# A change to a kernel

A Trainium2 kernel in Tile for eight cores. Each change is traced through the code before it is run; then its result is given, and at the end why.

## The inputs

From the reference program:

~~~python
kernel_name = 'mk_prb_d1_jaxref_r8_58dbd1'
~~~

The reference program's inputs, by name, type and shape, before any split over the cores:

~~~text
L0_attn_x: bfloat16 [16, 512, 128]
L0_attn_ln_g: bfloat16 [128]
L0_attn_ln_b: bfloat16 [128]
L0_attn_Wq: bfloat16 [128, 128]
L0_attn_bq: bfloat16 [128]
L0_attn_Wk: bfloat16 [128, 128]
L0_attn_bk: bfloat16 [128]
L0_attn_Wv: bfloat16 [128, 128]
L0_attn_bv: bfloat16 [128]
L0_ffn_router_w: bfloat16 [8, 128]
L0_ffn_expert_bias: bfloat16 [8]
L0_ffn_w1: bfloat16 [8, 256, 128]
L0_ffn_w3: bfloat16 [8, 256, 128]
L0_ffn_w2: bfloat16 [8, 128, 256]
L0_ffn_sw1: bfloat16 [2, 256, 128]
L0_ffn_sw3: bfloat16 [2, 256, 128]
L0_ffn_sw2: bfloat16 [2, 128, 256]
~~~

## The kernel

This version passes the check below.

~~~python
import ml_dtypes
import numpy as np
from concourse import mybir
import concourse.bass as bass
F32 = mybir.dt.float32
BF = mybir.dt.bfloat16
I32 = mybir.dt.int32
U32 = mybir.dt.uint32
AF = mybir.ActivationFunctionType
ALU = mybir.AluOpType
AX = mybir.AxisListType
EPS = 1e-5
SHIFT = 60.0
SAFE_BOUND = 132.0
NT = 23
def input_shard_spec():
    return {"L0_attn_x": (("core_a", "core_b", "hbm"), None, None)}
def _consts():
    p = np.arange(128)
    ident = np.eye(128)
    blockones = (p[:, None] // 8 == np.arange(16)[None, :]).astype(np.float64)
    sel = np.zeros((128, 64))
    for j in range(4):
        for c in range(9):
            sel[32 * j + c, 16 * j + c] = 1.0
    before = (p[:, None] < p[None, :]).astype(np.float64)
    bfc = np.concatenate([ident, blockones, sel, before], axis=1).astype(ml_dtypes.bfloat16)
    mk = (p[:, None] % 32 // 8 == np.arange(4)[None, :]).astype(np.float32)
    h = np.arange(16)
    spare_row = 32 * (h // 4) + 8 * ((h % 4 + 1) % 4)
    place = np.zeros((128, 4, 128))
    spare = np.zeros((128, 4))
    for i in h:
        place[i, i % 4, spare_row[i]] = 1.0
        spare[spare_row[i], i % 4] = 1.0
    bfc = np.concatenate([bfc, place.reshape(128, 512).astype(ml_dtypes.bfloat16)], axis=1)
    iota = np.tile(np.arange(8, dtype=np.float32)[None, :], (128, 1))
    e = np.arange(8)
    before8 = np.tile((e[None, :] < e[:, None]).astype(np.float32).reshape(1, 64), (128, 1))
    iota24 = np.tile(np.arange(24, dtype=np.float32)[None, :], (128, 1))
    fc = np.concatenate(
        [mk, iota, np.eye(128), spare, 1.0 - spare, before8, iota24], axis=1
    ).astype(np.float32)
    return bfc, fc
def kernel(tc, ins, outs):
    nc = tc.nc
    out = outs[0]
    x = ins["L0_attn_x"]
    bfc_np, fc_np = _consts()
    bfc_d = nc.inline_tensor(bfc_np, name="bf_consts")
    fc_d = nc.inline_tensor(fc_np, name="f_consts")
    xs_d = nc.dram_tensor("xs_dram", [128 * NT, 128], BF)
    y_d = nc.dram_tensor("y_dram", [128 * NT, 128], F32)
    with tc.sbuf_pool(name="sb", bufs=1) as sb, tc.sbuf_pool(name="work", bufs=2) as wk, tc.sbuf_pool(
        name="pp", bufs=16
    ) as pp, tc.psum_pool(name="psS", bufs=3) as psS, tc.psum_pool(name="psB", bufs=1) as psB:
        x_sb = sb.tile([128, 2, 4, 128], BF, name="x_sb")
        for b in range(2):
            nc.sync.dma_start(out=x_sb[:, b], in_=x[b].rearrange("(p j) d -> p j d", p=128))
        bfc = sb.tile([128, 848], BF, name="bfc")
        nc.scalar.dma_start(out=bfc[:, 0:208], in_=bfc_d[:, 0:208])
        fc = sb.tile([128, 236], F32, name="fc")
        ident, blk, sel = bfc[:, 0:128], bfc[:, 128:144], bfc[:, 144:208]
        before = bfc[:, 208:336]
        before8, iota24 = fc[:, 148:212], fc[:, 212:236]
        place = bfc[:, 336:848].rearrange("p (g m) -> p g m", g=4)
        spare, kept = fc[:, 140:144], fc[:, 144:148]
        kmask, iota8, identf = fc[:, 0:4], fc[:, 4:12], fc[:, 12:140]
        w1s = sb.tile([128, 4, 128], BF, name="w1s")
        w3s = sb.tile([128, 4, 128], BF, name="w3s")
        w2s = sb.tile([128, 2, 2, 128], BF, name="w2s")
        wcat = sb.tile([128, 3, 16, 128], BF, name="wcat")
        gg = sb.tile([128, 6, 2, 512], BF, name="gg")
        w2r = gg[:, 0:2].rearrange("p g a t -> p (g a t)").rearrange("p (a e d) -> p a e d", a=2, d=128)
        wt = sb.tile([128, 6, 4, 3, 2, 128], BF, name="wt")
        wts = [wt[:, g] for g in range(6)]
        xrT = sb.tile([128, 2, 512], BF, name="xrT")
        wqkv = sb.tile([128, 3, 128], BF, name="wqkv")
        def tload(dst, src):
            nc.sync.dma_start(out=dst, in_=src, transpose=True)
        tload(w1s[:].rearrange("p t h -> p (t h)"), ins["L0_ffn_sw1"].rearrange("e h d -> (e h) d"))
        for i, n in enumerate(("L0_attn_Wq", "L0_attn_Wk", "L0_attn_Wv")):
            nc.sync.dma_start(out=wqkv[:, i], in_=ins[n][:, :])
        tload(xrT[:].rearrange("p b t -> p (b t)"), x.rearrange("b t d -> (b t) d"))
        nc.sync.dma_start(out=fc[:], in_=fc_d[:, :])
        nc.sync.dma_start(out=bfc[:, 208:336], in_=bfc_d[:, 208:336])
        def late_loads():
            tload(wcat[:, 0].rearrange("p t h -> p (t h)"), ins["L0_ffn_w1"].rearrange("e h d -> (e h) d"))
            tload(wcat[:, 1].rearrange("p t h -> p (t h)"), ins["L0_ffn_w3"].rearrange("e h d -> (e h) d"))
            tload(w2r.rearrange("p a e d -> p a (e d)"), ins["L0_ffn_w2"].rearrange("e d h -> (e d) h"))
            for a in range(2):
                nc.sync.dma_start(out=wcat[:, 2].rearrange("p (e a) d -> p a e d", a=2)[:, a], in_=w2r[:, a])
            nc.sync.dma_start(out=bfc[:, 336:848], in_=bfc_d[:, 336:848])
        def small_loads():
            tload(w3s[:].rearrange("p t h -> p (t h)"), ins["L0_ffn_sw3"].rearrange("e h d -> (e h) d"))
            tload(w2s[:].rearrange("p a e d -> p a (e d)"), ins["L0_ffn_sw2"].rearrange("e d h -> (e d) h"))
        vecs = sb.tile([128, 3], BF, name="vecs")
        for i, n in enumerate(("L0_attn_ln_g", "L0_attn_ln_b", "L0_attn_bq")):
            nc.gpsimd.dma_start(out=vecs[:, i : i + 1], in_=ins[n][:].rearrange("(p o) -> p o", o=1))
        bv = sb.tile([128, 128], BF, name="bv")
        nc.gpsimd.dma_start(
            out=bv[:], in_=ins["L0_attn_bv"][:].rearrange("(o p) -> o p", o=1).to_broadcast([128, 128])
        )
        rw_n = sb.tile([8, 128], BF, name="rw_n")
        nc.gpsimd.dma_start(out=rw_n[:], in_=ins["L0_ffn_router_w"][:, :])
        eb = sb.tile([128, 8], BF, name="eb")
        nc.gpsimd.dma_start(
            out=eb[:], in_=ins["L0_ffn_expert_bias"][:].rearrange("(o p) -> o p", o=1).to_broadcast([128, 8])
        )
        epsc = sb.tile([128, 1], F32, name="epsc")
        nc.vector.memset(epsc[:, 0:1], EPS)
        onesb = sb.tile([128, 128], BF, name="onesb")
        nc.vector.memset(onesb[:], 1.0)
        kg = sb.tile([128, 4, 2, 512], BF, name="kg")
        vp = sb.tile([128, 2, 4, 16, 32], BF, name="vp")
        def clear_v(b, eng):
            eng.memset(vp[:, b].rearrange("p k h c -> p (k h c)").bitcast(F32), 0.0)
            eng.memset(vp[:, b, :, :, 8:9], 1.0)
        clear_v(0, nc.vector)
        warm = sb.tile([128, 2], F32, name="warm")
        nc.scalar.activation(warm[:, 0:1], epsc[:, 0:1], AF.Sqrt)
        bc = lambda ap, sh: ap.to_broadcast(sh)
        mv = sb.tile([128, 2, 4, 2], F32, name="mv")
        rs = sb.tile([128, 2, 2, 4], F32, name="rs")
        xn = sb.tile([128, 2, 4, 128], BF, name="xn")
        xb = sb.tile([128, 2, 4, 128], BF, name="xb")
        xnT = sb.tile([128, 2, 512], BF, name="xnT")
        xaT = sb.tile([128, 2, 512], BF, name="xaT")
        sts = sb.tile([128, 2, 4, 6], F32, name="sts")
        def stat(b, j):
            nc.vector.bn_stats(sts[:, b, j], x_sb[:, b, j])
        def aggr(b, j):
            nc.vector.bn_aggr(mv[:, b, j], sts[:, b, j])
        ve = sb.tile([128, 2, 2, 4], F32, name="ve")
        mhalf = sb.tile([128, 8], F32, name="mhalf")
        nc.vector.memset(mhalf[:], -0.5)
        def var_eps(b, kind):
            if kind:
                nc.vector.tensor_scalar(ve[:, b, 1], mv[:, b, :, 1], 1.0 + EPS, EPS * EPS, ALU.mult, ALU.add)
            else:
                nc.vector.tensor_scalar(ve[:, b, 0], mv[:, b, :, 1], EPS, None, ALU.add)
        def rstd_pow(out_, in_):
            nc.gpsimd.tensor_tensor(out_, in_, mhalf[:, 0 : in_.shape[1]], ALU.pow)
        nmr = sb.tile([128, 3, 4], F32, name="nmr")
        def norm_rows(b, kind, js=range(4)):
            dst = (xn, xb)[kind]
            for j in js:
                rstd = rs[:, b, kind, j : j + 1]
                if b == 0 and kind:
                    nc.vector.tensor_scalar(
                        dst[:, b, j], x_sb[:, b, j], mv[:, b, j, 0:1], rstd, ALU.subtract, ALU.mult
                    )
                else:
                    nc.gpsimd.tensor_scalar(
                        dst[:, b, j], x_sb[:, b, j], rstd, nmr[:, kind if b else 2, j : j + 1], ALU.mult, ALU.add
                    )
        tps = {}
        def norm_t(b, kind, tag):
            tp = tps[b, kind] = bank(tag, BF, "tp")
            for j in range(4):
                nc.tensor.transpose(tp[:, j * 128 : j * 128 + 128], (xn, xb)[kind][:, b, j], ident)
        def norm_evac(b, kind):
            if kind == 0:
                nc.vector.tensor_copy(xnT[:, b], tps[b, 0][:])
            else:
                nc.vector.tensor_scalar(xaT[:, b], tps[b, 1][:], vecs[:, 0:1], vecs[:, 1:2], ALU.mult, ALU.add)
        def bank(tag, dtype=F32, name="bk"):
            return (psS if tag == "S" else psB).tile([128, 512], dtype, name=name, tag=tag)
        ggs = sb.tile([128, 2, 4, 512], BF, name="ggs")
        def shared_h1(b, pair):
            hp = psS.tile([128, 2, 512], F32, name="hp", tag="S")
            u = 2 * pair
            for i in range(2):
                nc.tensor.matmul(hp[:, i], lhsT=w1s[:, u + i], rhs=xnT[:, b], start=True, stop=True)
            nc.scalar.activation(ggs[:, b, u : u + 2], hp[:], AF.Silu)
        def shared_h3(b, u, tag):
            h3 = bank(tag, name="h3")
            nc.tensor.matmul(h3[:], lhsT=w3s[:, u], rhs=xnT[:, b], start=True, stop=True)
            nc.vector.tensor_tensor(ggs[:, b, u], h3[:], ggs[:, b, u], ALU.mult)
        base = sb.tile([128, 2, 4, 128], F32, name="base")
        def shared_w2(b, tag, qts=range(4)):
            fp = bank(tag, name="fp")
            for qt in qts:
                for u in range(4):
                    nc.tensor.matmul(
                        fp[:, qt * 128 : qt * 128 + 128],
                        lhsT=ggs[:, b, u, qt * 128 : qt * 128 + 128],
                        rhs=w2s[:, u % 2, u // 2],
                        start=(u == 0),
                        stop=(u == 3),
                    )
            bv_ = base[:, b, qts.start : qts.stop].rearrange("p q d -> p (q d)")
            xv = (base if b else x_sb)[:, b, qts.start : qts.stop].rearrange("p q d -> p (q d)")
            nc.vector.tensor_tensor(bv_, fp[:, 128 * qts.start : 128 * qts.stop], xv, ALU.add)
        s_u = sb.tile([128, 2, 8], U32, name="s_u")
        wch = sb.tile([128, 2, 8], F32, name="wch")
        ek = sb.tile([1, 24], I32, name="ek")
        xgT = sb.tile([128, 6, 4, 128], BF, name="xgT")
        ysb = sb.tile([128, 2, 512], F32, name="ysb")
        yg = wcat[:, 0:2].rearrange("p m u d -> p (m u d)").bitcast(F32).rearrange("p (t c d) -> p t c d", t=8, c=2)
        def tiles(g):
            return range(4 * g, min(4 * g + 4, NT))
        def blank():
            nc.sync.dma_start(
                out=xs_d[:, :].rearrange("(p a) d -> p (a d)", p=128),
                in_=vp[:].rearrange("p b k h c -> p (b k h c)")[:, 0 : 128 * NT],
            )
        sent = []
        def dispatch(t):
            for c in range(2):
                i = nc.gpsimd.indirect_dma_start(
                    out=xs_d[:, :],
                    out_offset=bass.IndirectOffsetOnAxis(ap=s_u[:, c, t : t + 1], axis=0),
                    in_=xn[:, t // 4, t % 4],
                    in_offset=None,
                )
                for o in sent:
                    tc.declare_no_dep(i.ins, o.ins, reason="every (token, choice) has a slot of its own")
                sent.append(i)
        def fetch(ks, engine=mybir.EngineType.SP):
            queue = nc.sync if engine == mybir.EngineType.SP else nc.gpsimd
            for k in ks:
                v = nc.values_load(
                    ek[0:1, k : k + 1],
                    engines=[engine],
                    min_val=0,
                    max_val=14,
                    skip_runtime_bounds_check_because="clamped to 7 and doubled when computed",
                )
                queue.dma_start(out=wt[:, k // 4, k % 4], in_=wcat[:, :, bass.ds(v, 2)])
        def turn(g0, g1):
            a0, a1 = 4 * g0, min(4 * g1, NT)
            nc.sync.dma_start(
                out=xgT[:, g0:g1].rearrange("p g a s -> p (g a s)")[:, 0 : 128 * (a1 - a0)],
                in_=xs_d[128 * a0 : 128 * a1, :],
                transpose=True,
            )
        def routed_h1(g):
            hp = psS.tile([128, 2, 512], F32, name="hp", tag="S")
            w = 128 * len(tiles(g))
            for h in range(2):
                for i, k in enumerate(tiles(g)):
                    nc.tensor.matmul(
                        hp[:, h, 128 * i : 128 * i + 128],
                        lhsT=wts[g][:, i, 0, h],
                        rhs=xgT[:, g, i],
                        start=True,
                        stop=True,
                    )
            nc.scalar.activation(gg[:, g, :, 0:w], hp[:, :, 0:w], AF.Silu)
        def routed_h3(g, h, tag):
            h3 = bank(tag, name="h3")
            w = 128 * len(tiles(g))
            for i, k in enumerate(tiles(g)):
                nc.tensor.matmul(
                    h3[:, 128 * i : 128 * i + 128], lhsT=wts[g][:, i, 1, h], rhs=xgT[:, g, i], start=True, stop=True
                )
            nc.vector.tensor_tensor(gg[:, g, h, 0:w], h3[:, 0:w], gg[:, g, h, 0:w], ALU.mult)
        def routed_w2(g, tag):
            yp = bank(tag, name="y")
            n = len(tiles(g))
            for i, k in enumerate(tiles(g)):
                for h in range(2):
                    nc.tensor.matmul(
                        yp[:, 128 * i : 128 * i + 128],
                        lhsT=gg[:, g, h, 128 * i : 128 * i + 128],
                        rhs=wts[g][:, i, 2, h],
                        start=(h == 0),
                        stop=(h == 1),
                    )
            ys = ysb[:, g % 2]
            nc.vector.tensor_copy(ys[:, 0 : 128 * n], yp[:, 0 : 128 * n])
            nc.sync.dma_start(
                out=y_d[512 * g : 512 * g + 128 * n, :].rearrange("(a p) d -> p a d", p=128),
                in_=ys[:, 0 : 128 * n].rearrange("p (a d) -> p a d", d=128),
            )
        def collect(t):
            for c in range(2):
                nc.gpsimd.indirect_dma_start(
                    out=yg[:, t, c],
                    out_offset=None,
                    in_=y_d[:, :],
                    in_offset=bass.IndirectOffsetOnAxis(ap=s_u[:, c, t : t + 1], axis=0),
                )
        def combine(t):
            for c in range(2):
                bt = base[:, t // 4, t % 4]
                prev = x_sb[:, 1, t % 4] if t >= 4 and c == 0 else bt
                nc.vector.scalar_tensor_tensor(bt, yg[:, t, c], wch[:, c, t : t + 1], prev, ALU.mult, ALU.add)
        qT = sb.tile([128, 2, 512], BF, name="qT")
        qx = sb.tile([128, 3, 2, 512], BF, name="qx")
        kT = sb.tile([128, 2, 512], BF, name="kT")
        kc = sb.tile([128, 2, 512], BF, name="kc")
        nkb = sb.tile([128, 2], F32, name="nkb")
        def QG(g, b, cols, r):
            return qT[r, b, cols] if g == 0 else qx[r, g - 1, b, cols]
        ps = {}
        bqs = sb.tile([128, 1], F32, name="bqs")
        def q_part(b, tag):
            pq = bank(tag, name="pq")
            nc.tensor.matmul(pq[:], lhsT=wqkv[:, 0], rhs=xaT[:, b], start=True, stop=True)
            ps["q", b] = pq
        def q_evac(b):
            if b == 0:
                nc.scalar.activation(qT[:, b], ps["q", b][:], AF.Identity, bias=bqs[:], scale=8.0**-0.5)
            else:
                nc.vector.tensor_scalar(qT[:, b], ps["q", b][:], vecs[:, 2:3], 8.0**-0.5, ALU.add, ALU.mult)
        def q_copies(b):
            nc.sync.dma_start(out=qx[:, 0, b], in_=qT[:, b])
            nc.sync.dma_start(out=qx[:, 1:3, b], in_=qT[:, b].unsqueeze(1).to_broadcast([128, 2, 512]))
        def k_part(b, tag):
            pk = bank(tag, name="pk")
            nc.tensor.matmul(pk[:], lhsT=wqkv[:, 1], rhs=xaT[:, b], start=True, stop=True)
            ps["k", b] = pk
        def k_evac(b):
            nc.vector.tensor_scalar(
                kT[:, b], ps["k", b][:], 1.0, 0.0, ALU.mult, ALU.add, accum_out=nkb[:, b : b + 1]
            )
            nc.vector.tensor_scalar(nkb[:, b : b + 1], nkb[:, b : b + 1], -1.0 / 512, None, ALU.mult)
        def k_centre(b):
            eng = nc.vector
            eng.tensor_scalar(kc[:, b], kT[:, b], 1.0, nkb[:, b : b + 1], ALU.mult, ALU.add)
        def k_mask(b, gs, parts=(slice(0, 512),)):
            for g in gs:
                if b or g == 0:
                    for cols in parts:
                        nc.vector.tensor_scalar(
                            kg[:, g, b, cols], kT[:, b, cols], nkb[:, b : b + 1], kmask[:, g : g + 1], ALU.add, ALU.mult
                        )
                else:
                    nc.gpsimd.tensor_scalar(kg[:, g, b], kc[:, b], kmask[:, g : g + 1], 0.0, ALU.mult, ALU.add)
        def v_part(b, tag):
            pv = psB.tile([128, 4, 128], F32, name="pv", tag=tag)
            for kt in range(4):
                nc.tensor.matmul(
                    pv[:, kt], lhsT=xaT[:, b, kt * 128 : kt * 128 + 128], rhs=wqkv[:, 2], start=True, stop=True
                )
            ps["v", b] = pv
        def v_evac(b):
            nc.vector.tensor_tensor(
                vp[:, b, :, :, 0:8],
                ps["v", b][:].rearrange("p k (h d) -> p k h d", d=8),
                bc(bv[:].rearrange("p (h d) -> p h d", d=8).unsqueeze(1), [128, 4, 16, 8]),
                ALU.add,
            )
        rt = {}
        def router_a(tag):
            rp = bank(tag, BF, "rp")
            nc.tensor.transpose(rp[:, 0:8], rw_n[:], ident[0:8, 0:8])
            rt["rwT"] = sb.tile([128, 8], BF, name="rwT")
            nc.vector.tensor_copy(rt["rwT"][:], rp[:, 0:8])
        def router_mm(tag):
            rwT = rt["rwT"]
            lp = rt["lp"] = psB.tile([128, 9, 8], F32, name="lp", tag=tag)
            for t in range(8):
                lhs = xrT[:, t // 4].rearrange("d (p j) -> d j p", j=4)[:, t % 4]
                nc.tensor.matmul(lp[:, t], lhsT=lhs, rhs=rwT[:], start=True, stop=True)
            nc.tensor.matmul(lp[:, 8], lhsT=onesb[:], rhs=rwT[:], start=True, stop=True)
        def router_steps():
            lp = rt["lp"]
            S = [128, 8, 8]
            ls = sb.tile([128, 9, 8], F32, name="ls")
            nc.vector.tensor_copy(ls[:], lp[:])
            yield
            lg = sb.tile(S, F32, name="lg")
            t1 = sb.tile(S, F32, name="t1")
            mu = mv[:].rearrange("p b j s -> p (b j) s")[:, :, 0:1]
            nc.vector.tensor_tensor(t1[:], bc(mu, S), bc(ls[:, 8:9], S), ALU.mult)
            yield
            nc.vector.tensor_tensor(lg[:], ls[:, 0:8], t1[:], ALU.subtract)
            yield
            nc.vector.tensor_tensor(
                lg[:].rearrange("p (b j) e -> p b j e", b=2),
                lg[:].rearrange("p (b j) e -> p b j e", b=2),
                bc(rs[:, :, 0].unsqueeze(3), [128, 2, 4, 8]),
                ALU.mult,
            )
            yield
            nc.vector.tensor_tensor(lg[:], lg[:], bc(eb[:].unsqueeze(1), S), ALU.add)
            yield
            mx = sb.tile(S, F32, name="mx")
            ix = sb.tile(S, U32, name="ix")
            for t in range(8):
                nc.vector.max(mx[:, t], lg[:, t])
            yield
            df = rt["df"] = sb.tile([128, 8], F32, name="df")
            nc.vector.tensor_tensor(df[:], mx[:, :, 0], mx[:, :, 1], ALU.subtract)
            for t in range(8):
                nc.vector.max_index(ix[:, t], mx[:, t], lg[:, t])
            yield
            oh = sb.tile([128, 2, 8, 8], F32, name="oh")
            iota = iota8.unsqueeze(1)
            nc.vector.tensor_tensor(oh[:, 0], bc(iota, S), bc(ix[:, :, 0:1], S), ALU.is_equal)
            nc.vector.tensor_tensor(oh[:, 1], bc(iota, S), bc(ix[:, :, 1:2], S), ALU.is_equal)
            m = sb.tile([128, 64], BF, name="m")
            flat = lambda ap: ap.rearrange("p t e -> p (t e)")
            nc.vector.tensor_tensor(m[:], flat(oh[:, 0]), flat(oh[:, 1]), ALU.add)
            yield
            rk = bank(rt["tag"], name="rk")
            nc.tensor.matmul(rk[:, 64:72], lhsT=onesb[:], rhs=m[:, 0:8], start=True, stop=False, skip_group_check=True)
            for t in range(1, 8):
                nc.tensor.matmul(
                    rk[:, 64:72], lhsT=onesb[:], rhs=m[:, 8 * t : 8 * t + 8], start=False, stop=(t == 7),
                    skip_group_check=True,
                )
            nc.tensor.matmul(rk[:, 0:64], lhsT=before, rhs=m[:], start=True, stop=False, skip_group_check=True)
            for t in range(1, 8):
                nc.tensor.matmul(
                    rk[:, 8 * t : 64], lhsT=onesb[:], rhs=m[:, 0 : 64 - 8 * t], start=False, stop=(t == 7),
                    skip_group_check=True,
                )
            nq = sb.tile([128, 8], F32, name="nq")
            nc.vector.tensor_scalar(nq[:], rk[:, 64:72], 1.0 / 128, None, ALU.mult)
            yield
            c88 = sb.tile(S, F32, name="c88")
            nc.vector.tensor_tensor(c88[:], bc(iota8.unsqueeze(1), S), bc(nq[:].unsqueeze(2), S), ALU.is_lt)
            te = sb.tile([128, 8], F32, name="te")
            nc.vector.tensor_reduce(te[:], c88[:], op=ALU.add, axis=AX.X)
            yield
            b88 = before8.rearrange("p (e f) -> p e f", e=8)
            nc.vector.tensor_tensor(c88[:], b88, bc(te[:].unsqueeze(1), S), ALU.mult)
            tb = sb.tile([128, 8], F32, name="tb")
            nc.vector.tensor_reduce(tb[:], c88[:], op=ALU.add, axis=AX.X)
            yield
            sl = sb.tile(S, F32, name="sl")
            rk3 = rk[:, 0:64].rearrange("p (t e) -> p t e", e=8)
            nc.vector.scalar_tensor_tensor(sl[:], bc(tb[:].unsqueeze(1), S), 128.0, rk3, ALU.mult, ALU.add)
            nc.vector.tensor_tensor(
                oh[:].rearrange("p c t e -> p c (t e)"),
                oh[:].rearrange("p c t e -> p c (t e)"),
                bc(flat(sl[:]).unsqueeze(1), [128, 2, 64]),
                ALU.mult,
            )
            sf = sb.tile([128, 16], F32, name="sf")
            nc.vector.tensor_reduce(sf[:], oh[:].rearrange("p c t e -> p (c t) e"), op=ALU.add, axis=AX.X)
            yield
            nc.vector.tensor_copy(s_u[:].rearrange("p c t -> p (c t)"), sf[:])
            yield
            ee = sb.tile([1, 8], F32, name="ee")
            nc.vector.tensor_tensor(ee[:], tb[0:1], te[0:1], ALU.add)
            ce = sb.tile([1, 24, 8], F32, name="ce")
            E8 = [1, 24, 8]
            nc.vector.tensor_tensor(ce[:], bc(ee[:].unsqueeze(1), E8), bc(iota24[0:1].unsqueeze(2), E8), ALU.is_le)
            ef = sb.tile([1, 24], F32, name="ef")
            nc.vector.tensor_reduce(ef[:], ce[:], op=ALU.add, axis=AX.X)
            nc.vector.tensor_scalar(ek[:], ef[:], 7.0, 2.0, ALU.min, ALU.mult)
            yield
        def router_th():
            th = rt["th"] = sb.tile([128, 8], F32, name="th")
            nc.scalar.activation(th[:], rt["df"][:], AF.Tanh, scale=0.5)
        def router_weights():
            th = rt["th"]
            nc.vector.tensor_scalar(wch[:, 0], th[:], 0.5, 0.5, ALU.mult, ALU.add)
            nc.vector.tensor_scalar(wch[:, 1], th[:], -0.5, 0.5, ALU.mult, ALU.add)
        yall = sb.tile([128, 2, 4, 4, 4, 8], F32, name="yall")
        flag = sb.tile([1, 2], I32, name="flag")
        sq = gg[:, 5]
        bd = {}
        def squares(b):
            eng = nc.vector if b else nc.gpsimd
            eng.tensor_tensor(sq[:, 0], qT[:, b], qT[:, b], ALU.mult)
            nc.vector.tensor_tensor(sq[:, 1], kc[:, b], kc[:, b], ALU.mult)
        def bound_mm(tag):
            np_ = bank(tag, name="np")[:, 0:128].rearrange("p (t i h) -> p t i h", t=4, i=2)
            for t in range(4):
                for i in range(2):
                    nc.tensor.matmul(
                        np_[:, t, i], lhsT=sq[:, i, t * 128 : t * 128 + 128], rhs=blk, start=True, stop=True
                    )
            bd["np"] = np_
        def bound_a():
            bd["nm"] = wk.tile([128, 32], F32, name="nm")
            nc.vector.tensor_reduce(bd["nm"][:], bd["np"].rearrange("p t i h -> p (i h) t"), op=ALU.max, axis=AX.X)
        def bound_b(tag):
            tp = bank(tag, name="nmT")[0:32, 0:128]
            nc.tensor.transpose(tp, bd["nm"][:], identf)
            bd["cm"] = wk.tile([32, 1], F32, name="cm32")
            nc.vector.tensor_reduce(bd["cm"][:], tp, op=ALU.max, axis=AX.X)
        def bound_c(tag, b):
            rp = bank(tag, name="rowp")[0:1, 0:32]
            nc.tensor.matmul(rp, lhsT=bd["cm"][:], rhs=identf[0:32, 0:32], start=True, stop=True)
            row = wk.tile([1, 32], F32, name="row")
            nc.vector.tensor_copy(row[:], rp)
            nc.vector.tensor_tensor(row[:, 0:16], row[:, 0:16], row[:, 16:32], ALU.mult)
            bm = wk.tile([1, 1], F32, name="bm")
            nc.vector.tensor_reduce(bm[:], row[:, 0:16], op=ALU.max, axis=AX.X)
            nc.vector.tensor_scalar(flag[:, b : b + 1], bm[:], SAFE_BOUND * SAFE_BOUND, None, ALU.is_le)
        cmx = sb.tile([128, 4, 16], F32, name="cmx")
        cmb = sb.tile([128, 4, 16], BF, name="cmb")
        cmt = sb.tile([16, 4, 128], BF, name="cmt")
        def true_max(b):
            for h in range(16):
                j, g = h // 4, h % 4
                r = slice(32 * j, 32 * j + 32)
                for qt in range(4):
                    s2 = bank("m0", name="s2")
                    nc.tensor.matmul(
                        s2[:], lhsT=QG(g, b, slice(128 * qt, 128 * qt + 128), r), rhs=kg[r, g, b], start=True, stop=True
                    )
                    nc.vector.tensor_reduce(cmx[:, qt, h : h + 1], s2[:], op=ALU.max, axis=AX.X)
            nc.vector.tensor_scalar(cmb[:], cmx[:], -1.0, SHIFT, ALU.mult, ALU.add)
            cp = bank("m0", BF, "cmp")[0:16, :].rearrange("h (q t) -> h q t", q=4)
            for qt in range(4):
                nc.tensor.transpose(cp[:, qt], cmb[:, qt], ident)
            nc.vector.tensor_copy(cmt[:], cp)
            for g in range(4):
                nc.vector.tensor_scalar(kg[:, g, b], kg[:, g, b], spare[:, g : g + 1], None, ALU.add)
                pl = bank("m0", name="pl")
                nc.tensor.matmul(
                    pl[:], lhsT=place[0:16, g], rhs=cmt[:].rearrange("h q t -> h (q t)"), start=True, stop=True
                )
                qd = qT[:, b] if g == 0 else qx[:, g - 1, b]
                nc.vector.scalar_tensor_tensor(qd, qd, kept[:, g : g + 1], pl[:], ALU.mult, ALU.add)
        outt = sb.tile([128, 2, 4, 4, 4, 8], BF, name="outt")
        ptiles, avt = {}, {}
        groups = [(b, qh, g) for b in range(2) for qh in range(2) for g in range(4)]
        def halves(G, kp):
            i = G - 12
            return i // 2, 2 * (i % 2) + kp
        def scores_half(G, kp, split):
            qp, g = halves(G, kp)
            ss = [psS.tile([128, 2, 4, 2, 64], F32, name="s", tag="S") for _ in range(2)]
            for jps in ((1,), (0,)) if split else ((0, 1),):
                for kt in range(4):
                    for jp in jps:
                        for j in (2 * jp, 2 * jp + 1):
                            r = slice(32 * j, 32 * j + 32)
                            nc.tensor.matmul(
                                ss[j // 2][:, j % 2, kt],
                                lhsT=kg[r, g, 1, kt * 128 : kt * 128 + 128],
                                rhs=QG(g, 1, slice(256, 512), r).rearrange("r (q p) -> r q p", q=2)[
                                    :, :, 64 * qp : 64 * qp + 64
                                ],
                                start=True,
                                stop=True,
                            )
                for jp in jps:
                    p = ptiles[G, kp, jp] = pp.tile([128, 2, 4, 128], BF, name="p")
                    sv = ss[jp][:].rearrange("k j t q p -> k j t (q p)")
                    for js in (slice(0, 1), slice(1, 2)) if (G, kp, jp) == (15, 1, 1) else (slice(0, 2),):
                        nc.scalar.activation(p[:, js], sv[:, js], AF.Exp, bias=-SHIFT)
        def redo_scores(G, kp):
            b, qh, g = groups[G]
            for j in range(4):
                r = slice(32 * j, 32 * j + 32)
                s1 = bank("m0", name="s1")
                for k2 in range(2):
                    kt = 2 * kp + k2
                    nc.tensor.matmul(
                        s1[:, 256 * k2 : 256 * k2 + 256],
                        lhsT=kg[r, g, b, kt * 128 : kt * 128 + 128],
                        rhs=QG(g, b, slice(qh * 256, qh * 256 + 256), r),
                        start=True,
                        stop=True,
                    )
                p = ptiles[G, kp, j // 2][:, j % 2].rearrange("k t q -> k (t q)")
                nc.scalar.activation(p, s1[:], AF.Exp, bias=-SHIFT)
        def scores(G, kp, split=False):
            b, qh, g = groups[G]
            if G >= 12:
                scores_half(G, kp, split)
                return
            ss = [psS.tile([128, 2, 2, 256], F32, name="s", tag="S") for _ in range(2)]
            for jps in ((0,), (1,)) if split else ((0, 1),):
                for k2 in range(2):
                    kt = 2 * kp + k2
                    for jp in jps:
                        for j in (2 * jp, 2 * jp + 1):
                            r = slice(32 * j, 32 * j + 32)
                            nc.tensor.matmul(
                                ss[j // 2][:, j % 2, k2],
                                lhsT=kg[r, g, b, kt * 128 : kt * 128 + 128],
                                rhs=QG(g, b, slice(qh * 256, qh * 256 + 256), r),
                                start=True,
                                stop=True,
                            )
                for jp in jps:
                    ptiles[G, kp, jp] = pp.tile([128, 2, 2, 256], BF, name="p")
                    nc.scalar.activation(ptiles[G, kp, jp][:], ss[jp][:], AF.Exp, bias=-SHIFT)
        def weighted(G, kp, jps=(0, 1)):
            b, qh, g = groups[G]
            if kp == 0 and 0 in jps:
                avt[G] = psB.tile([128, 512], F32, name="av", tag="m0")
            av = avt[G]
            if G >= 12:
                g = halves(G, kp)[1]
                for kt in range(4):
                    for jp in jps:
                        for i in range(2):
                            j = 2 * jp + i
                            nc.tensor.matmul(
                                av[32 * j : 32 * j + 32, 128 * kp : 128 * kp + 128],
                                lhsT=vp[:, 1, kt, 4 * j + g],
                                rhs=ptiles[G, kp, jp][:, i, kt],
                                start=(kt == 0),
                                stop=(kt == 3),
                                skip_group_check=True,
                            )
                return
            for k2 in range(2):
                kt = 2 * kp + k2
                for jp in jps:
                    for i in range(2):
                        j = 2 * jp + i
                        nc.tensor.matmul(
                            av[32 * j : 32 * j + 32, 0:256],
                            lhsT=vp[:, b, kt, 4 * j + g],
                            rhs=ptiles[G, kp, jp][:, i, k2],
                            start=(kt == 0),
                            stop=(kt == 3),
                            skip_group_check=True,
                        )
        avss = {}
        def av_evac(G, cols=slice(0, 256)):
            avss[G] = wk.tile([128, 256], BF, name="avs")
            nc.vector.tensor_copy(avss[G][:, cols], avt[G][:, cols])
        def finish_half(G, tag, kps=(0, 1)):
            qp, g = halves(G, kps[0])
            n = len(kps)
            r = slice(64 * qp, 64 * qp + 64)
            ypb = psB.tile([128, 512], F32, name="yp", tag=tag)
            yp = ypb[r, 0 : 128 * n].rearrange("p (k q c) -> p k q c", k=n, q=2)
            for i, kp in enumerate(kps):
                for q in range(2):
                    c = 128 * kp + 64 * q
                    nc.tensor.matmul(yp[:, i, q], lhsT=avss[G][:, c : c + 64], rhs=sel, start=True, stop=True)
            normalize(ypb, r, g, n)
        def normalize(ypb, r, g, n, between=None):
            yp = ypb[r, 0 : 128 * n].rearrange("p (k j c) -> p k j c", k=n, c=16)
            rc = wk.tile([128, 2, 8], F32, name="rch")
            nc.vector.reciprocal(rc[r, 0:n], yp[:, :, :, 8])
            if between:
                between()
            nc.vector.tensor_tensor(
                yall[r, 1, 2:4].rearrange("p q j g d -> p g (q j) d")[:, g : g + n],
                yp[:, :, :, 0:8],
                bc(rc[r, 0:n].unsqueeze(3), [r.stop - r.start, n, 8, 8]),
                ALU.mult,
            )
        def weighted_direct(ypb, kp, jp):
            for j in (2 * jp, 2 * jp + 1):
                for q in range(2):
                    c = 64 * q + 16 * j
                    for kt in range(4):
                        nc.tensor.matmul(
                            ypb[64:128, c : c + 16],
                            lhsT=ptiles[15, kp, jp][:, j % 2, kt, 64 * q : 64 * q + 64],
                            rhs=vp[:, 1, kt, 4 * j + 2 + kp, 0:16],
                            start=(kt == 0),
                            stop=(kt == 3),
                        )
        def finish(G, tag="m1"):
            if G >= 12:
                finish_half(G, tag)
                return
            b, qh, g = groups[G]
            avs = avss.pop(G)
            ypb = psB.tile([128, 512], F32, name="yp", tag=tag)
            yp = ypb[:, 0:128].rearrange("p (q j c) -> p q j c", q=2, j=4)
            for q in range(2):
                nc.tensor.matmul(
                    yp[:, q].rearrange("p j c -> p (j c)"),
                    lhsT=avs[:, q * 128 : q * 128 + 128],
                    rhs=sel,
                    start=True,
                    stop=True,
                )
            rc = wk.tile([128, 2, 4], F32, name="rc")
            nc.vector.reciprocal(rc[:], yp[:, :, :, 8])
            qs = slice(2 * qh, 2 * qh + 2)
            nc.vector.tensor_tensor(
                yall[:, b, qs, :, g], yp[:, :, :, 0:8], bc(rc[:].unsqueeze(3), [128, 2, 4, 8]), ALU.mult
            )
        def last_add(qp, g0, g1):
            r = slice(64 * qp, 64 * qp + 64)
            merge = lambda ap: ap[r, 1, 2:4].rearrange("p q j g d -> p (q j) (g d)")[:, :, 8 * g0 : 8 * g1]
            nc.vector.tensor_tensor(
                merge(outt),
                merge(yall),
                base[r, 1, 2:4].rearrange("p q (j e) -> p (q j) e", j=4)[:, :, 8 * g0 : 8 * g1],
                ALU.add,
            )
        every = sb.tile([128, 4, 8, 256], BF, name="every")
        def send(c, r=slice(0, 128)):
            b, qh = c // 2, c % 2
            qs = slice(2 * qh, 2 * qh + 2)
            src = outt[r, b, qs].rearrange("p q j g d -> p (q j g d)")
            if c < 3:
                nc.vector.tensor_tensor(
                    src,
                    yall[:, b, qs].rearrange("p q j g d -> p (q j g d)"),
                    base[:, b, qs].rearrange("p q d -> p (q d)"),
                    ALU.add,
                )
            got = every[r, c]
            name = "s%d_%d" % (c, r.start)
            with tc.collective(replica_groups=[list(range(8))], shared_outs=[got], sems=1, stream=name) as cc:
                (recv,) = cc.sems
                inc = cc.remote_dma_broadcast_einops(got, src, remote_sem=recv, repeat="R p f -> S p R f")
                cc.wait_inc(recv, inc, acquire=[got])
            ov = out.rearrange("(r b) (p h f) d -> b h p r (f d)", b=2, p=128, h=2)[b, qh, r]
            half = ov.shape[0] // 2
            for h in (slice(0, half), slice(half, 2 * half)):
                nc.sync.dma_start(out=ov[h], in_=got[h])
        def send_last():
            rs_ = [slice(64, 88), slice(88, 128)]
            src = [outt[r, 1, 2:4].rearrange("p q j g d -> p (q j g d)") for r in rs_]
            got = [every[r, 3] for r in rs_]
            with tc.collective(replica_groups=[list(range(8))], shared_outs=got, sems=2, stream="last") as cc:
                incs = [
                    cc.remote_dma_broadcast_einops(g, s, remote_sem=sem, repeat="R p f -> S p R f")
                    for g, s, sem in zip(got, src, cc.sems)
                ]
                for g, inc, sem in zip(got, incs, cc.sems):
                    cc.wait_inc(sem, inc, acquire=[g])
            for g, r, queue in zip(got, rs_, (nc.scalar, nc.sync)):
                ov = out.rearrange("(r b) (p h f) d -> b h p r (f d)", b=2, p=128, h=2)[1, 1, r]
                queue.dma_start(out=ov, in_=g)
        E = mybir.EngineType
        A, B = "m0", "m1"
        with tc.manual_schedule(engines={E.PE, E.Activation, E.DVE, E.Pool, E.SP}):
            def keep_warm(n, pool, tag):
                wm = pool.tile([128, 512], F32, name="wm", tag=tag)
                for i in range(n):
                    nc.tensor.matmul(
                        wm[:].rearrange("p (a c) -> p a c", a=4),
                        lhsT=onesb[:],
                        rhs=onesb[:].unsqueeze(1).to_broadcast([128, 4, 128]),
                        start=True,
                        stop=True,
                    )
            keep_warm(10, psS, "S")
            clear_v(1, nc.gpsimd)
            blank()
            small_loads()
            stat(0, 0)
            for j in range(1, 4):
                stat(0, j)
                aggr(0, j - 1)
            aggr(0, 3)
            var_eps(0, 0)
            var_eps(0, 1)
            merged = lambda t, b: t[:, b].rearrange("p k j -> p (k j)")
            nc.scalar.activation(merged(rs, 0), merged(ve, 0), AF.Sqrt)
            nc.scalar.activation(warm[:, 1:2], warm[:, 0:1], AF.Exp)
            nc.vector.tensor_scalar(bqs[:], vecs[:, 2:3], 8.0**-0.5, None, ALU.mult)
            stat(1, 0)
            nc.vector.reciprocal(merged(rs, 0), merged(rs, 0))
            norm_rows(0, 1)
            norm_t(0, 1, A)
            norm_evac(0, 1)
            k_part(0, A)
            q_part(0, B)
            k_evac(0)
            q_evac(0)
            q_copies(0)
            k_mask(0, (0,), (slice(0, 256),))
            late_loads()
            scores(0, 0, True)
            k_mask(0, (0,), (slice(256, 512),))
            k_centre(0)
            squares(0)
            nc.vector.scalar_tensor_tensor(
                nmr[:, 2], rs[:, 0, 0], -1.0, mv[:, 0, :, 0], ALU.mult, ALU.mult
            )
            k_mask(0, (1,))
            stat(1, 1)
            stat(1, 2)
            aggr(1, 0)
            stat(1, 3)
            aggr(1, 1)
            aggr(1, 2)
            aggr(1, 3)
            var_eps(1, 0)
            var_eps(1, 1)
            rstd_pow(merged(rs, 1), merged(ve, 1))
            scores(0, 1)
            router_a(B)
            bound_mm(A)
            bound_a()
            router_mm(B)
            bound_b(A)
            scores(1, 0)
            rt["tag"] = B
            R = router_steps()
            step = lambda: next(R)
            step()
            bound_c(A, 0)
            step()
            nc.vector.scalar_tensor_tensor(
                nmr[:, 0:2], rs[:, 1], -1.0, bc(mv[:, 1, :, 0].unsqueeze(1), [128, 2, 4]), ALU.mult, ALU.mult
            )
            step()
            step()
            k_mask(0, (2, 3))
            norm_rows(0, 0)
            norm_rows(1, 0)
            norm_rows(1, 1)
            step()
            v_part(0, A)
            step()
            step()
            scores(1, 1)
            step()
            scores(2, 0)
            v_evac(0)
            step()
            step()
            scores(2, 1)
            router_th()
            def redo_if_unsafe(b, spec):
                v = nc.values_load(flag[0:1, b : b + 1], min_val=0, max_val=1)
                with tc.If(v == 0):
                    true_max(b)
                    for G in spec:
                        for kp in range(2):
                            redo_scores(G, kp)
            redo_if_unsafe(0, (0, 1, 2))
            def av(G):
                weighted(G, 0)
                weighted(G, 1)
                av_evac(G)
            def items():
                tags = [B, A]
                for g in range(6):
                    for h in range(2):
                        routed_h3(g, h, tags[0])
                        tags.reverse()
                        yield
                    if g:
                        routed_w2(g - 1, tags[0])
                        tags.reverse()
                        yield
                routed_w2(5, tags[0])
                yield
            I = items()
            item = lambda n: [next(I) for _ in range(n)]
            scores(3, 0)
            step()
            step()
            step()
            for t in range(8):
                dispatch(t)
            av(0)
            norm_t(1, 1, B)
            norm_evac(1, 1)
            scores(3, 1)
            finish(0, B)
            step()
            router_weights()
            fetch(range(12))
            for g in (0, 2, 4):
                turn(g, g + 2)
            fetch(range(12, 20), E.Pool)
            av(1)
            scores(4, 0)
            k_part(1, B)
            k_evac(1)
            scores(4, 1)
            finish(1, A)
            q_part(1, B)
            q_evac(1)
            q_copies(1)
            fetch(range(20, NT))
            k_mask(1, (0,))
            scores(5, 0)
            av(2)
            k_mask(1, (1,))
            k_centre(1)
            scores(5, 1)
            finish(2, B)
            squares(1)
            av(3)
            scores(6, 0)
            norm_t(0, 0, B)
            norm_evac(0, 0)
            k_mask(1, (2,))
            scores(6, 1)
            finish(3, B)
            av(4)
            bound_mm(B)
            bound_a()
            scores(7, 0)
            bound_b(B)
            finish(4, A)
            k_mask(1, (3,))
            scores(7, 1)
            bound_c(B, 1)
            av(5)
            shared_h1(0, 0)
            shared_h1(0, 1)
            redo_if_unsafe(1, ())
            finish(5, B)
            av(6)
            routed_h1(0)
            routed_h1(1)
            finish(6, B)
            norm_t(1, 0, A)
            norm_evac(1, 0)
            shared_h3(0, 0, B)
            routed_h1(2)
            shared_h1(1, 0)
            shared_h3(0, 1, A)
            item(1)
            shared_h1(1, 1)
            item(1)
            routed_h1(3)
            item(2)
            routed_h1(4)
            item(1)
            routed_h1(5)
            item(1)
            scores(8, 0)
            item(3)
            scores(8, 1)
            item(3)
            scores(9, 0)
            item(3)
            scores(9, 1)
            item(3)
            v_part(1, B)
            v_evac(1)
            for t in range(5):
                collect(t)
            scores(10, 0)
            av(7)
            shared_h3(0, 2, B)
            scores(10, 1)
            finish(7, B)
            av(8)
            shared_h3(0, 3, B)
            scores(11, 0)
            finish(8, B)
            av(9)
            shared_w2(0, B, range(0, 2))
            scores(11, 1)
            finish(9, B)
            av(10)
            shared_w2(0, B, range(2, 4))
            combine(0)
            scores(12, 0)
            finish(10, B)
            av(11)
            combine(1)
            send(0)
            collect(5)
            collect(6)
            scores(12, 1)
            finish(11, A)
            shared_h3(1, 0, B)
            combine(2)
            scores(13, 0)
            av(12)
            shared_h3(1, 1, B)
            combine(3)
            send(1)
            collect(7)
            scores(13, 1)
            finish(12, A)
            shared_h3(1, 2, B)
            combine(4)
            scores(14, 0)
            av(13)
            shared_h3(1, 3, B)
            combine(5)
            scores(14, 1)
            finish(13, A)
            shared_w2(1, B, range(0, 2))
            combine(6)
            combine(7)
            send(2)
            scores(15, 0)
            av(14)
            shared_w2(1, B, range(2, 4))
            scores(15, 1)
            last_add(0, 0, 4)
            send(3, slice(0, 64))
            last = slice(64, 128)
            yp2 = psB.tile([128, 512], F32, name="yp2", tag=B)
            weighted_direct(yp2, 0, 0)
            weighted_direct(yp2, 0, 1)
            finish_half(14, A)
            yp3 = psS.tile([128, 512], F32, name="yp3", tag="S")
            weighted_direct(yp3, 1, 0)
            weighted_direct(yp3, 1, 1)
            normalize(yp2, last, 2, 1, between=lambda: last_add(1, 0, 2))
            normalize(yp3, last, 3, 1, between=lambda: last_add(1, 2, 3))
            last_add(1, 3, 4)
            send_last()
~~~

## The check

Each version is built for the chip and then run in the instruction-level simulator with its race detector on. The run must end, and the outputs must be finite and agree with the reference within bounds. A version can fail by a data race, a semaphore race, a deadlock, NaN or inf, wrong values, a read of memory that it has not written, or a refusal by the build. The simulator fills memory that was never written with NaN and refuses most reads of bytes that still belong to an earlier tile. Tile gives a tile its slot at its first write; tiles of one tag take their slots in the order in which the code first writes them, while other ready work may be reordered; a deadlock over slots is found when the kernel is built.

## Change 1, to the kernel above

~~~diff
--- before.py
+++ after.py
@@ -190,7 +190,7 @@
                         stop=(u == 3),
                     )
             bv_ = base[:, b, qts.start : qts.stop].rearrange("p q d -> p (q d)")
-            xv = (base if b else x_sb)[:, b, qts.start : qts.stop].rearrange("p q d -> p (q d)")
+            xv = x_sb[:, b, qts.start : qts.stop].rearrange("p q d -> p (q d)")
             nc.vector.tensor_tensor(bv_, fp[:, 128 * qts.start : 128 * qts.stop], xv, ALU.add)
         s_u = sb.tile([128, 2, 8], U32, name="s_u")
         wch = sb.tile([128, 2, 8], F32, name="wch")
@@ -285,8 +285,7 @@
         def combine(t):
             for c in range(2):
                 bt = base[:, t // 4, t % 4]
-                prev = x_sb[:, 1, t % 4] if t >= 4 and c == 0 else bt
-                nc.vector.scalar_tensor_tensor(bt, yg[:, t, c], wch[:, c, t : t + 1], prev, ALU.mult, ALU.add)
+                nc.vector.scalar_tensor_tensor(bt, yg[:, t, c], wch[:, c, t : t + 1], bt, ALU.mult, ALU.add)
         qT = sb.tile([128, 2, 512], BF, name="qT")
         qx = sb.tile([128, 3, 2, 512], BF, name="qx")
         kT = sb.tile([128, 2, 512], BF, name="kT")
@@ -875,6 +874,8 @@
             norm_t(0, 0, B)
             norm_evac(0, 0)
             k_mask(1, (2,))
+            v_part(1, A)
+            v_evac(1)
             scores(6, 1)
             finish(3, B)
             av(4)
@@ -884,6 +885,8 @@
             bound_b(B)
             finish(4, A)
             k_mask(1, (3,))
+            norm_t(1, 0, B)
+            norm_evac(1, 0)
             scores(7, 1)
             bound_c(B, 1)
             av(5)
@@ -895,8 +898,6 @@
             routed_h1(0)
             routed_h1(1)
             finish(6, B)
-            norm_t(1, 0, A)
-            norm_evac(1, 0)
             shared_h3(0, 0, B)
             routed_h1(2)
             shared_h1(1, 0)
@@ -918,8 +919,6 @@
             item(3)
             scores(9, 1)
             item(3)
-            v_part(1, B)
-            v_evac(1)
             for t in range(5):
                 collect(t)
             scores(10, 0)
@@ -941,37 +940,37 @@
             scores(12, 0)
             finish(10, B)
             av(11)
+            shared_h3(1, 0, B)
             combine(1)
             send(0)
             collect(5)
             collect(6)
             scores(12, 1)
             finish(11, A)
-            shared_h3(1, 0, B)
+            shared_h3(1, 1, B)
             combine(2)
             scores(13, 0)
             av(12)
-            shared_h3(1, 1, B)
+            shared_h3(1, 2, B)
             combine(3)
             send(1)
             collect(7)
             scores(13, 1)
             finish(12, A)
-            shared_h3(1, 2, B)
-            combine(4)
+            shared_h3(1, 3, B)
             scores(14, 0)
             av(13)
-            shared_h3(1, 3, B)
+            shared_w2(1, B, range(0, 2))
+            combine(4)
             combine(5)
+            send(2)
             scores(14, 1)
             finish(13, A)
-            shared_w2(1, B, range(0, 2))
+            shared_w2(1, B, range(2, 4))
             combine(6)
-            combine(7)
-            send(2)
             scores(15, 0)
             av(14)
-            shared_w2(1, B, range(2, 4))
+            combine(7)
             scores(15, 1)
             last_add(0, 0, 4)
             send(3, slice(0, 64))
~~~

### Trace

1. The hunks, in order.
 - `shared_w2`: `xv` is always `x_sb`; for b=1 it was `base`. Touches `base[:,1]` and `x_sb[:,1]`.
 - `combine`: the third operand is always `bt`.
 - `v_part(1, A)`/`v_evac(1)` move up to just before `scores(6, 1)`; tag goes from B (m1) to A (m0). Touches `vp[:,1]`.
 - `norm_t(1, 0, B)`/`norm_evac(1, 0)` move up to before `scores(7, 1)`; tag goes from A to B. Touches `xnT[:,1]`.
 - Both old sites are removed.
 - Tail: `shared_h3(1,u,B)` moves earlier. Both `shared_w2(1,B,..)` now precede combines 4..7. `send(2)` moves before `scores(14, 1)`, and `combine(7)` after `av(14)`.

2. Is `base[:,1]` initialised and accumulated exactly once? Its first write is now `bv_ = fp + x_sb`, which overwrites. `combine` then does `bt = yg*wch + bt` for c=0 and c=1. Any combine of t=4..7 ahead of its `shared_w2` would read memory that it has not written.
 - After `av(13)`: `shared_w2(1, B, range(0, 2))` writes blocks 0 and 1, then `combine(4)`, `combine(5)`.
 - After `finish(13, A)`: `range(2, 4)` writes blocks 2 and 3, then `combine(6)`; after `av(14)`, `combine(7)`.
 - All these are DVE instructions on one tile, written in that order inside `manual_schedule`, with dependencies tracked. The residual x enters once, through `x_sb`, and the sum remains x + shared + two routed terms.
 Closed. The operands are PSUM F32 plus SBUF BF into SBUF F32, with one PSUM input, within the Trainium skill's limit for a VectorE instruction (PSUM page).

3. Does the first `shared_w2(1)` see all four `ggs[:,1,u]`? The multiplications are u=0 after `av(11)`, u=1 after `finish(11, A)`, u=2 after `av(12)`, u=3 after `finish(12, A)`. The call follows `av(13)`. Their inputs, `Silu` from `shared_h1(1, 0)` and `shared_h1(1, 1)`, stand among the items, before `scores(8, 0)`. Nothing is missing.

4. Do readers of `base` get finished blocks? `send(2)` has b=1, qh=0 and reads `base[:,1,0:2]`, after combines 4 and 5. It also reads `yall[:,1,0:2]` from G=8..11; `finish(11, A)` stands before `scores(13, 0)`. `last_add(0, 0, 4)` reads `base[0:64,1,2:4]` after `combine(7)`. The gathers are `collect(0..4)` before `scores(10, 0)`, `collect(5)` and `collect(6)` after `send(0)`, `collect(7)` after `send(1)`; each precedes its combine. Sends remain in order 0,1,2,3, and `collect(7)` still precedes `send(2)`, so no new waiting cycle appears there.

5. Can the moved `v_part(1, A)` deadlock on m0, which has one slot? The preceding m0 tile is `av(3)`, whose `av_evac(3)` was written before `scores(6, 0)`. The `pv` tile is [128,4,128] F32, 2 KiB, one bank, and is drained by `v_evac(1)` at once. The next m0 tile is `av(4)`. No older m0 tile has an access written later. Inputs: `xaT[:,1]` comes from `norm_evac(1, 1)` before `scores(3, 1)`.

6. Does the earlier `v_evac(1)` spoil `vp[:,1]`? `clear_v(1, nc.gpsimd)` wrote the zeros and ones at the start, and `blank()` reads 2944 of the 4096 elements per partition, part of b=1. Both are earlier in code, so write-after-read and write-after-write are tracked, and the DMA's completion is awaited. Columns 0:8 alone are rewritten; column 8 keeps 1.0. Readers of b=1 begin with `av(8)`. Groups up to 7 read b=0. This only lengthens the interval before use.

7. Does `norm_t(1, 0, B)` collide in m1? Before it, m1 held `np`, read by `bound_a`, then `nmT`, reduced in `bound_b` into SBUF `cm`. After it comes `rowp` in `bound_c(B, 1)`, which reads `cm` only. The transposes read `xn[:,1]`, produced by `norm_rows(1, 0)`, and write BF, matching the input type. `norm_evac` drains the tile into `xnT[:,1]`; the first reader is `shared_h1(1, 0)`. Between lies `redo_if_unsafe(1, ())`, which uses only m0, empty after `av(5)` evacuates.

8. Do the removed sites and the tail leave the tags alternating safely? m1: `finish(6, B)`, then `shared_h3(0, 0, B)`; later items drain each tile; then `shared_h3(0, 2, B)`. Tail m1: `finish(10)`, h3 u=0,1,2,3, `fp`, `fp`, `yp2`, each evacuated before the next. Tail m0: av(11), yp(11), av(12), yp(12), av(13), yp(13), av(14), yp(14). `av_evac` fills `avss` before each `finish`. No slot cycle was found.

9. New memory: none. Each moved read has a writer under the same name. The riskiest access is the combine's read of `base[:,1]` as accumulator, closed by `shared_w2(1, B, range(0, 2))` and `range(2, 4)` standing before combines 4 and 6. No fault was found; the forecast is a pass.

Verdict before the run: it passes the check (chance of passing: 95 in 100).

### Result

The version passed the check.

## Why change 1 passed

A near version read memory that it had not written, or went out of bounds:

~~~text
concourse.bass_interp.WorkerFailure: Worker process crashed during simulation: 1 (exit code 1), 2 (exit code 1), 3 (exit code 1), 4 (exit code 1), 5 (exit code 1), 6 (exit code 1), 7 (exit code 1), 8 (exit code 1)
Worker 1 raised RuntimeError: Attempt to read data for sbuf tensor base_162 (id: 37) accessed memory that's partially uninitialized
(The other workers' errors are in this exception's `raised`, and on stderr.)
~~~

From that version to this one:

~~~diff
--- before.py
+++ after.py
@@ -191,5 +191,5 @@
                     )
             bv_ = base[:, b, qts.start : qts.stop].rearrange("p q d -> p (q d)")
-            xv = (base if b else x_sb)[:, b, qts.start : qts.stop].rearrange("p q d -> p (q d)")
+            xv = x_sb[:, b, qts.start : qts.stop].rearrange("p q d -> p (q d)")
             nc.vector.tensor_tensor(bv_, fp[:, 128 * qts.start : 128 * qts.stop], xv, ALU.add)
         s_u = sb.tile([128, 2, 8], U32, name="s_u")
@@ -286,6 +286,5 @@
             for c in range(2):
                 bt = base[:, t // 4, t % 4]
-                prev = x_sb[:, 1, t % 4] if t >= 4 and c == 0 else bt
-                nc.vector.scalar_tensor_tensor(bt, yg[:, t, c], wch[:, c, t : t + 1], prev, ALU.mult, ALU.add)
+                nc.vector.scalar_tensor_tensor(bt, yg[:, t, c], wch[:, c, t : t + 1], bt, ALU.mult, ALU.add)
         qT = sb.tile([128, 2, 512], BF, name="qT")
         qx = sb.tile([128, 3, 2, 512], BF, name="qx")
@@ -960,8 +959,8 @@
             finish(12, A)
             shared_h3(1, 3, B)
-            combine(4)
             scores(14, 0)
             av(13)
             shared_w2(1, B, range(0, 2))
+            combine(4)
             combine(5)
             send(2)
~~~

The order that could break is between `combine(t)` for t=4..7 and `shared_w2(1, ..)`, since both write `base[:,1]`. Now `xv = x_sb[:, b, ...]` makes `shared_w2` the initialiser. `combine` only accumulates, through `bt`. So each half of `shared_w2` must precede its own combines. It does: `shared_w2(1, B, range(0, 2))` stands before `combine(4)` and `combine(5)`, and `shared_w2(1, B, range(2, 4))` before `combine(6)` and `combine(7)`.

The near version kept the older roles. `combine` with c=0 started from `x_sb`, and `shared_w2(1)` read `base`. It called `combine(4)`, then `shared_w2(1, B, range(0, 2))`, then `combine(5)`. Block 0 of `base[:,1]` was written, block 1 was not, and the call reads both. The message, "sbuf tensor base_162" "partially uninitialized", names no instruction; this read is the likely one. Filling block 1 alone would not have been enough, because its later `combine(5)` restarts from `x_sb` and drops the shared term (not run).

In the kernel before the change, `combine(4)` and `combine(5)` preceded the first half, and `combine(6)` and `combine(7)` the second, which protected the same lines. The deciding rule, write before read, comes from the code and the message.

On a chip. No chip run of this version is shown, and a pass in the simulator leaves that open.

The trace in hindsight. The forecast was right. Step 2 decided it: it identified `shared_w2` as the new first write and placed each combine after its half.

Step 1 is false in "Both `shared_w2(1,B,..)` now precede combines 4..7": `range(2, 4)` stands after `combine(4)` and `combine(5)` and precedes only `combine(6)` and `combine(7)`. Step 2 gives the right order.

The 2944 of 4096 elements in step 6 recount correctly, as do the m0 and m1 sequences in steps 5, 7 and 8. The pass settles the slot doubts for this build and the tracked reuse of `vp[:,1]` in the simulator. No step rested on left-out lines.

To carry over. When a change moves the initialising term of an accumulator from one helper to another, check for every block that the new initialiser is called before each accumulating call, and that helpers covering several blocks find all of them in the state they expect.
